# A change to a kernel

A Trainium2 kernel in raw Bass. Each change is traced through the code before it is run; then its result is given, and at the end why.

## The inputs

From the reference program:

~~~python
kernel_name = 'mk_seq_postln_d1_jaxref_r8_9f6494'
_drawn_inputs = setup_inputs
def setup_inputs(seed: int=0):
    np.random.seed(seed)
    _w = jnp.asarray
    def _L0_attn_setup():
        import jax, jax.numpy as jnp
        import numpy as np
        import math
        DIM = 128
        NUM_HEADS = 16
        HEAD_DIM = DIM // NUM_HEADS
        BATCH = 4
        SEQ = 512
        def _feature_map(x, R):
            x = x / math.sqrt(HEAD_DIM)
            proj = jnp.einsum('bhnd,dm->bhnm', x, R)
            sq_norm = jnp.sum(x * x, axis=-1, keepdims=True)
            return jnp.exp(proj - 0.5 * sq_norm)
        key = jax.random.key(seed)
        ks = jax.random.split(key, 10)
        s = 1.0 / math.sqrt(DIM)
        return {'x': jax.random.normal(ks[0], (BATCH, SEQ, DIM), dtype=jnp.float32), 'Wq': jax.random.normal(ks[1], (DIM, DIM), dtype=jnp.float32) * s, 'bq': jax.random.normal(ks[2], (DIM,), dtype=jnp.float32) * 0.01, 'Wk': jax.random.normal(ks[3], (DIM, DIM), dtype=jnp.float32) * s, 'bk': jax.random.normal(ks[4], (DIM,), dtype=jnp.float32) * 0.01, 'Wv': jax.random.normal(ks[5], (DIM, DIM), dtype=jnp.float32) * s, 'bv': jax.random.normal(ks[6], (DIM,), dtype=jnp.float32) * 0.01, 'Wo': jax.random.normal(ks[7], (DIM, DIM), dtype=jnp.float32) * s, 'bo': jax.random.normal(ks[8], (DIM,), dtype=jnp.float32) * 0.01, 'R': jax.random.normal(ks[9], (HEAD_DIM, HEAD_DIM), dtype=jnp.float32) * 0.4}
    _L0_attn_in = _L0_attn_setup()
    def _L0_ffn_setup():
        import jax, jax.numpy as jnp
        import numpy as np
        E, H, I, K = (8, 128, 256, 2)
        B, S = (4, 256)
        key = jax.random.key(seed)
        k1, k2, k3, k4 = jax.random.split(key, 4)
        x = jax.random.normal(k1, (B, S, H), dtype=jnp.float32)
        router_w = jax.random.uniform(k2, (E, H), dtype=jnp.float32, minval=-1.0, maxval=1.0) / np.sqrt(H).astype(np.float32)
        w13 = jax.random.normal(k3, (E, H, 2 * I), dtype=jnp.float32) * 0.02
        w2 = jax.random.normal(k4, (E, I, H), dtype=jnp.float32) * 0.02
        return {'x': x, 'router_w': router_w, 'w13': w13, 'w2': w2}
    _L0_ffn_in = _L0_ffn_setup()
    _d = {'L0_attn_x': _L0_attn_in['x'], 'L0_attn_Wq': _L0_attn_in['Wq'], 'L0_attn_bq': _L0_attn_in['bq'], 'L0_attn_Wk': _L0_attn_in['Wk'], 'L0_attn_bk': _L0_attn_in['bk'], 'L0_attn_Wv': _L0_attn_in['Wv'], 'L0_attn_bv': _L0_attn_in['bv'], 'L0_attn_Wo': _L0_attn_in['Wo'], 'L0_attn_bo': _L0_attn_in['bo'], 'L0_attn_R': _L0_attn_in['R'], 'L0_ffn_router_w': _L0_ffn_in['router_w'], 'L0_ffn_w13': _L0_ffn_in['w13'], 'L0_ffn_w2': _L0_ffn_in['w2']}
    _x0 = _d['L0_attn_x']
    _d['L0_attn_x'] = jax.random.normal(jax.random.fold_in(jax.random.key(seed), 1), (32, 256, 128), dtype=_x0.dtype)
    del _x0
    return _d
def setup_inputs(seed=0):
    import zlib
    import numpy as np
    out = dict(_drawn_inputs(seed))
    spreads = {}
    factors = {'L0_attn_bq': 8.0,
     'L0_attn_bk': 8.0,
     'L0_attn_bo': 8.0,
     'L0_ffn_router_w': 8.0,
     'L0_ffn_w13': 8.0,
     'L0_ffn_w2': 8.0}
    for name, (base, spread) in spreads.items():
        noise = np.random.default_rng([zlib.crc32(name.encode()), seed]).standard_normal(out[name].shape)
        drawn = base * np.exp(spread * noise) if base else spread * noise
        out[name] = jnp.asarray(drawn.astype(out[name].dtype))
    for name, factor in factors.items():
        out[name] = (out[name] * factor).astype(out[name].dtype)
    return out
~~~

## The kernel

This version passes the check below. Parts that the changes do not touch are left out, as marked.

~~~python
from contextlib import ExitStack
import numpy as np
import concourse.bass as bass
from concourse import mybir
ALU = mybir.AluOpType
ACT = mybir.ActivationFunctionType
F32 = mybir.dt.float32
F32R = mybir.dt.float32r
BF16 = mybir.dt.bfloat16
U32 = mybir.dt.uint32
I32 = mybir.dt.int32
AX_X = mybir.AxisListType.X
P = 128
DIM = 128
HEADS = 16
HEAD_DIM = DIM // HEADS
BATCHES, SEQ = 32, 256
TOKENS = BATCHES * SEQ
EXPERTS = 8
INNER = 256
TOP_K = 2
LN_EPS = 1e-5
GT = 4
GROUPS = TOKENS // (GT * P)
TILES = TOKENS // P
HALVES = 2
HALF_GROUPS = GROUPS // HALVES
CONSTANTS = 10
PAYLOAD = 4
ROW = DIM + PAYLOAD
CHOICES = TOP_K * TOKENS
HALF_CHOICES = CHOICES // HALVES
UNROLL = 12
BLOCKS = -(-(HALF_CHOICES // P + EXPERTS - 1) // UNROLL) * UNROLL
REGION = TOKENS // HALVES + P
HALF_ROWS = EXPERTS * REGION + UNROLL * P
FILLS = HALVES * (EXPERTS + UNROLL)
TURNS = HALVES * BLOCKS // UNROLL
LEAD = 4
HALF_PAIRS = HALF_GROUPS // 2
QUADS = HALF_GROUPS // 4
FIRST_PAIRS = TURNS // 2 + 1
def moe_kernel(nc, x, weights_fold, weights_rest, w13, w2, out):
    with ExitStack() as ctx:
        def sb(name, shape, dt=F32):
            return ctx.enter_context(nc.sbuf_tensor(name, shape, dt))
        def bank(name, shape, dt=F32):
            return ctx.enter_context(nc.psum_tensor(name, shape, dt))
        def sem(name):
            return ctx.enter_context(nc.semaphore(name))
        sorted_rows = nc.dram_tensor("sorted_rows", [HALVES * HALF_ROWS, ROW], F32, kind="Internal").ap()
        expert_out = nc.dram_tensor("expert_out", [CHOICES + FILLS * P, DIM], F32, kind="Internal").ap()
        fold_s = sb("fold_s", [P, 3 * DIM + 2])
        r_s, wq_s, wk_s = (fold_s[:, n * DIM:(n + 1) * DIM] for n in range(3))
        bq_s, bk_s = fold_s[:, 3 * DIM:3 * DIM + 1], fold_s[:, 3 * DIM + 1:3 * DIM + 2]
        rest_s = sb("rest_s", [P, 6 * DIM + EXPERTS])
        wqT_s, wkT_s, wvT_s, woT_s, bv_s, bo_s = (rest_s[:, n * DIM:(n + 1) * DIM] for n in range(6))
        router_in = rest_s[:, 6 * DIM:6 * DIM + EXPERTS]
        router_s = sb("router_s", [P, EXPERTS])
        w13_s = sb("w13_s", [P, EXPERTS, 2 * INNER])
        w13_hi = sb("w13_hi", [P, EXPERTS, 2 * INNER], F32R)
        w13_lo = sb("w13_lo", [P, EXPERTS, 2 * INNER], F32R)
        w2_s = sb("w2_s", [P, EXPERTS, 2, DIM])
        ident = sb("ident", [P, P])
        head_mask = sb("head_mask", [P, HEADS, HEAD_DIM])
        neg_half_sum = sb("neg_half_sum", [P, P])
        blk_r = sb("blk_r", [P, P])
        wqrT, wkrT = sb("wqrT", [P, P]), sb("wkrT", [P, P])
        bqr, bkr = sb("bqr", [P, 1]), sb("bkr", [P, 1])
        before = sb("before", [P, P], BF16)
        ones_b = sb("ones_b", [P, P], BF16)
        bo_split = sb("bo_split", [P, GT, DIM], BF16)
        bo_rest = sb("bo_rest", [P, 2, DIM])
        iota_e = sb("iota_e", [P, EXPERTS], U32)
# ... lines 75 to 82 left out
        blk_f = sb("blk_f", [P, BLOCKS])
        blk_row_i = sb("blk_row_i", [P, HALVES, BLOCKS], I32)
        blk_row_f = sb("blk_row_f", [P, HALVES, BLOCKS])
        ones8 = sb("ones8", [P, EXPERTS])
        x_all = sb("x_all", [P, TILES, DIM])
        x_in = sb("x_in", [P, GT, DIM])
        xT = sb("xT", [P, GT * P])
        q_sq, k_sq = sb("q_sq", [P, GT * P]), sb("k_sq", [P, GT * P])
        q_feat, k_feat = sb("q_feat", [P, GT * P]), sb("k_feat", [P, GT * P])
        k_tok = sb("k_tok", [P, GT, DIM])
        v_tok = sb("v_tok", [P, GT, DIM])
        kv_den = sb("kv_den", [P, 2, DIM + HEADS])
        den = sb("den", [P, GT, HEADS])
# ... lines 96 to 149 left out
        B = [bank(f"bank{n}", [P, 512]) for n in range(8)]
        fold_in, rest_in, xg_in = sem("fold_in"), sem("rest_in"), sem("xg_in")
# ... lines 152 to 160 left out
        c_pool, c_dve, c_pe, c_act = sem("c_pool"), sem("c_dve"), sem("c_pe"), sem("c_act")
        pe_xT, pe_q, pe_k, pe_v, pe_fq, pe_fk = (sem(n) for n in ("pe_xT", "pe_q", "pe_k", "pe_v", "pe_fq", "pe_fk"))
        pe_kT, pe_kv, pe_att, pe_attT, pe_wo = (sem(n) for n in ("pe_kT", "pe_kv", "pe_att", "pe_attT", "pe_wo"))
        pe_x2T, pe_logit, pe_place = (sem(n) for n in ("pe_x2T", "pe_logit", "pe_place"))
        ac_xT, ac_q2, ac_k2, ac_fq, ac_fk, ac_kT = (sem(n) for n in ("ac_xT", "ac_q2", "ac_k2", "ac_fq", "ac_fk", "ac_kT"))
        ac_attT, ac_x2T, ac_rows, ac_exp8 = (sem(n) for n in ("ac_attT", "ac_x2T", "ac_rows", "ac_exp8"))
        dv_v, dv_kv, dv_den, dv_z, dv_att = (sem(n) for n in ("dv_v", "dv_kv", "dv_den", "dv_z", "dv_att"))
        dv_res, dv_stat, dv_mv, dv_eps, pl_rstd, dv_shift = (sem(n) for n in ("dv_res", "dv_stat", "dv_mv", "dv_eps", "pl_rstd", "dv_shift"))
        dv_top, dv_idx, dv_gap, dv_cho, dv_both = (sem(n) for n in ("dv_top", "dv_idx", "dv_gap", "dv_cho", "dv_both"))
        dv_sum, dv_wd, dv_wd2, dv_w1, dv_pay = (sem(n) for n in ("dv_sum", "dv_wd", "dv_wd2", "dv_w1", "dv_pay"))
        dv_place, dv_pick, dv_slot = (sem(n) for n in ("dv_place", "dv_pick", "dv_slot"))
        tb, fill_ready, table_ready = sem("tb"), sem("fill_ready"), sem("table_ready")
        d_xT, d_h, d_hT, d_y = (sem(n) for n in ("d_xT", "d_h", "d_hT", "d_y"))
# ... lines 174 to 176 left out
        def x_group(n):
            return x_all[:, n * GT:(n + 1) * GT, :].rearrange("p (h t) d -> p h t d", h=2)
        def live(g):
            return not isinstance(g, int) or 0 <= g < GROUPS
        def first(g):
            return isinstance(g, int) and g == 0
        def bc(ap, axis, shape):
            return ap.unsqueeze(axis).to_broadcast(shape)
        def constants_stand(eng):
            eng.wait_ge(c_dve, CONSTANTS)
        def known(eng, value):
            return value if isinstance(value, int) else eng.compute_val(value)
        def stage_a_turns(eng, turn):
            def straight(lo, hi, h):
                for i in range(lo, hi):
                    turn(i, h, i % 2)
            def pairs(lo, hi, h):
                with eng.Fori(lo, hi, 2) as i:
                    turn(i, h, lo % 2)
                    turn(i + 1, h, (lo + 1) % 2)
# ... lines 197 to 218 left out
            def load_groups(lo, hi):
                with sp.Fori(lo, hi) as n:
                    group = x_tok[bass.ds(n, 1)].rearrange("n p h t d -> (n p) h t d")
                    constants_stand(sp)
                    sp.wait_ge(pe_xT, n)
                    sp.dma_start(x_in_v, group).then_inc(xg_in, 16)
            def fill(h):
                sp.wait_ge(fill_ready, h + 1)
                for s in scattered:
                    sp.wait_ge(s, (h + 1) * (16 * HALF_CHOICES // P // 2))
                starts = nc.values_load_multi_w_load_instructions(
                    fill_at[0:1, h, :], (mybir.EngineType.SP,), min_val=0, max_val=HALVES * HALF_ROWS - P,
                    skip_runtime_bounds_check_because="a region has a block's rows to spare")[1]
                for e in range(EXPERTS):
                    sp.dma_start(sorted_rows[bass.ds(starts[e], P), :], fill_rows[:, h * EXPERTS + e, :]
                                 ).then_inc(filled[h], 16)
# ... lines 235 to 244 left out
            def load_pair(b, g, again):
                if again is not None:
                    read = known(sp, again)
                    constants_stand(sp)
                    sp.wait_ge(f_add, read)
                src = pair[g] if isinstance(g, int) else \
                    pair[bass.ds(g, 1)].rearrange("n p h e -> (n p) h e")
                sp.dma_start(pair_in[:, b, :, :, :].rearrange("p h a b -> p h (a b)"), src
                             ).then_inc(pair_loaded[b], 16)
# ... lines 254 to 323 left out
            def turn(i, h, par):
                c, d = i - 2, i - 3
                def scatter(t, k):
                    pool.indirect_dma_start(
                        out=sorted_rows[:, :],
                        out_offset=bass.IndirectOffsetOnAxis(
                            ap=slots[:, 1 - par, t, k:k + 1], axis=0),
                        in_=rows_now[:, 1 - par, t, :],
                        in_offset=None).then_inc(scattered[1 - par], 16)
                if live(c):
                    pool.wait_ge(dv_eps, c + 1)
                    nc.gpsimd.tensor_tensor(rstd[:, :], var_eps[:, :], minus_half[:, :], ALU.pow).then_inc(pl_rstd, 1)
                if live(d):
                    ready = known(pool, d + 1)
                    constants_stand(pool)
                    pool.wait_ge(dv_slot, ready)
                    pool.wait_ge(dv_pay, ready)
                    for t in range(GT):
                        scatter(t, 0)
                        scatter(t, 1)
            pool.wait_ge(c_dve, CONSTANTS)
            stage_a_turns(pool, turn)
            def inverse_std(b, g, again):
                if again is not None:
                    pool.wait_ge(f_fin, again)
                pool.wait_ge(f_eps, g + 1)
                nc.gpsimd.tensor_tensor(rstd2[:, b, :], var_eps2[:, b, :], minus_half[:, :],
                                        ALU.pow).then_inc(f_rstd, 1)
# ... lines 352 to 371 left out
            pool.wait_ge(f_fin, HALF_GROUPS)
            with pool.Fori(QUADS, 2 * QUADS) as q:
                for b in range(4):
                    inverse_std(b, 4 * q + b, 4 * q + b - 3)
        @block.scalar
        def _(act):
            act.wait_ge(c_pe, 2)
            nc.scalar.activation(wqrT[:, :], B[0][:, 0:P], ACT.Copy).then_inc(c_act, 1)
            nc.scalar.activation(wkrT[:, :], B[1][:, 0:P], ACT.Copy).then_inc(c_act, 1)
            nc.scalar.activation(bqr[:, :], B[0][:, P:P + 1], ACT.Copy).then_inc(c_act, 1)
            nc.scalar.activation(bkr[:, :], B[1][:, P:P + 1], ACT.Copy).then_inc(c_act, 1)
            act.wait_ge(rest_in, 16)
            nc.scalar.activation(router_s[:, :], router_in, ACT.Copy, scale=2.0).then_inc(c_act, 1)
            act.wait_ge(c_act, 5)
            def round_weights(experts):
                for e in experts:
                    nc.scalar.activation(w13_hi[:, e, :], w13_s[:, e, :], ACT.Copy, scale=2.0).then_inc(w13_h, 1)
            def turn(i, h, par):
                n, a, b, c = i + 1, i, i - 1, i - 2
                if live(a):
                    act.wait_ge(pe_q, a + 1)
                    nc.scalar.activation(q_sq[:, :], B[1][:, :], ACT.Square, bias=bq_s[:, :]).then_inc(ac_q2, 1)
                if live(b):
                    act.wait_ge(pe_kT, b + 1)
                    nc.scalar.activation(k_tok[:, :, :], B[3][:, :].rearrange("p (t d) -> p t d", t=GT),
                                         ACT.Copy).then_inc(ac_kT, 1)
                if live(a):
                    act.wait_ge(pe_k, a + 1)
                    nc.scalar.activation(k_sq[:, :], B[2][:, :], ACT.Square, bias=bk_s[:, :]).then_inc(ac_k2, 1)
                if live(c):
                    act.wait_ge(dv_shift, c + 1)
                    if not (isinstance(c, int) and c < 2):
                        act.wait_ge(scattered[par], (c - par) * (8 * TOP_K * GT))
                    for t in range(GT):
                        st = nc.scalar.activation(rows_now[:, par, t, 0:DIM], resid[:, t, :], ACT.Identity,
                                                  bias=shift[:, t:t + 1], scale=rstd[:, t:t + 1])
                    st.then_inc(ac_rows, 1)
                if live(a):
                    act.wait_ge(pe_fq, a + 1)
                    if not first(a):
                        act.wait_ge(pe_att, a)
                    nc.scalar.activation(q_feat[:, :], B[1][:, :], ACT.Exp, bias=bqr[:, :]).then_inc(ac_fq, 1)
                if live(c):
                    act.wait_ge(pe_x2T, c + 1)
                    nc.scalar.activation(x2T[:, :, :], B[6][:, :].rearrange("p (t d) -> p t d", t=GT),
                                         ACT.Copy).then_inc(ac_x2T, 1)
                if live(a):
                    act.wait_ge(pe_fk, a + 1)
                    nc.scalar.activation(k_feat[:, :], B[2][:, :], ACT.Exp, bias=bkr[:, :]).then_inc(ac_fk, 1)
                if live(b):
                    act.wait_ge(pe_attT, b + 1)
                    nc.scalar.activation(attnT[:, :, :], B[4][:, :].rearrange("p (t d) -> p t d", t=GT),
                                         ACT.Copy).then_inc(ac_attT, 1)
                if live(n):
                    act.wait_ge(pe_xT, n + 1)
                    nc.scalar.activation(xT[:, :], B[0][:, :], ACT.Copy).then_inc(ac_xT, 1)
                if live(c):
                    act.wait_ge(dv_gap, c + 1)
                    nc.scalar.activation(exp8[:, :, :], gap8[:, :, :], ACT.Exp).then_inc(ac_exp8, 1)
                if isinstance(i, int) and 0 <= i < 4:
                    act.wait_ge(w13_in, 16)
                    round_weights(range(i * EXPERTS // 4, (i + 1) * EXPERTS // 4))
            stage_a_turns(act, turn)
            def silu(j, u):
                act.wait_ge(d_h, j + 1)
                nc.scalar.activation(silu_g[:, u % 2, :], B[u % 2][:, 0:INNER], ACT.Silu).then_inc(d_silu, 1)
            def hidden_out(j, u):
                act.wait_ge(d_hT, j + 1)
                nc.scalar.activation(hiddenT[:, u % 2, :], B[2 + u % 2][:, 0:INNER], ACT.Copy).then_inc(d_hTc, 1)
            def round_x(j, u):
                act.wait_ge(d_xT, j + 1)
                nc.scalar.activation(blk_xT_hi[:, u % 2, :], B[4 + u % 2][:, 0:P], ACT.Copy).then_inc(d_xTh, 1)
# ... lines 444 to 485 left out
        def _(dve):
# ... lines 487 to 499 left out
            nc.vector.scalar_tensor_tensor(blk_r[:, :], r_s[:, :], float(HEAD_DIM) ** -0.5, hm,
                                           ALU.mult, ALU.mult).then_inc(c_dve, 1)
            dve.wait_ge(rest_in, 16)
            nc.vector.tensor_copy(bo_split[0:1, :, :], bc(bo_s[0:1, :], 1, [1, GT, DIM])).then_inc(c_dve, 1)
            dve.wait_ge(c_dve, 12)
            nc.vector.tensor_tensor(bo_rest[0:1, 0, :], bo_s[0:1, :], bo_split[0:1, 0, :],
                                    ALU.subtract).then_inc(c_dve, 1)
            dve.wait_ge(c_dve, 13)
            nc.vector.tensor_copy(bo_split[32:33, :, :], bc(bo_rest[0:1, 0, :], 1, [1, GT, DIM])).then_inc(c_dve, 1)
            dve.wait_ge(c_dve, 14)
            nc.vector.tensor_copy(bo_rest[32:33, 0, :], bo_rest[0:1, 0, :]).then_inc(c_dve, 1)
            dve.wait_ge(c_dve, 15)
            nc.vector.tensor_tensor(bo_rest[32:33, 1, :], bo_rest[32:33, 0, :], bo_split[32:33, 0, :],
                                    ALU.subtract).then_inc(c_dve, 1)
            dve.wait_ge(c_dve, 16)
            nc.vector.tensor_copy(bo_split[64:65, :, :], bc(bo_rest[32:33, 1, :], 1, [1, GT, DIM])).then_inc(c_dve, 1)
            grouped = [P, GT, HEADS, HEAD_DIM]
            def turn(i, h, par):
                a, b, c, d = i, i - 1, i - 2, i - 3
                if live(c):
                    dve.wait_ge(pe_wo, c + 1)
                    if isinstance(c, int) and c < 3:
                        dve.wait_ge(x_in_a, 16 * 3)
                    else:
                        dve.wait_ge(x_in_b, 16 * (GROUPS - 3))
                    nc.vector.tensor_tensor(resid[:, :, :], B[5][:, :].rearrange("p (t d) -> p t d", t=GT),
                                            x_all[:, bass.ds(c * GT, GT), :], ALU.add).then_inc(dv_res, 1)
# ... lines 527 to 553 left out
                            slots[:, 1 - par, :, :].rearrange("p t k -> p k t"),
                            picked[:, :, :, :], AX_X, ALU.add).then_inc(dv_slot, 1)
                if live(c):
                    dve.wait_ge(pl_rstd, c + 1)
                    nc.vector.scalar_tensor_tensor(shift[:, :], meanvar[:, :, 0], -1.0, rstd[:, :],
                                                   ALU.mult, ALU.mult).then_inc(dv_shift, 1)
                if live(b):
                    dve.wait_ge(pe_kv, b + 1)
                    nc.vector.tensor_tensor(
                        kv_den[:, :, 0:DIM], B[3][:, 0:2 * DIM].rearrange("p (a d) -> p a d", a=2),
                        bc(hm, 1, [P, 2, DIM]), ALU.mult).then_inc(dv_kv, 1)
                if live(a):
                    dve.wait_ge(pe_v, a + 1)
                    nc.vector.tensor_tensor(v_tok[:, :, :], B[0][:, :].rearrange("p (t d) -> p t d", t=GT),
                                            bc(bv_s[:, :], 1, [P, GT, DIM]), ALU.add).then_inc(dv_v, 1)
                if live(b):
                    dve.wait_ge(pe_att, b + 1)
                    att = [B[4 + m][:, 0:2 * (DIM + HEADS)].rearrange("p (t d) -> p t d", t=2) for m in range(2)]
                    for m in range(2):
                        st = nc.vector.tensor_scalar(den[:, 2 * m:2 * m + 2, :], att[m][:, :, DIM:DIM + HEADS],
                                                     1e-8, None, ALU.add)
                    st.then_inc(dv_den, 1)
                    dve.wait_ge(dv_den, b + 1)
                    nc.vector.reciprocal(zrec[:, :, :], den[:, :, :]).then_inc(dv_z, 1)
                    dve.wait_ge(dv_z, b + 1)
                    for m in range(2):
                        st = nc.vector.tensor_tensor(
                            attn[:, 2 * m:2 * m + 2, :].rearrange("p t (h e) -> p t h e", h=HEADS),
                            att[m][:, :, 0:DIM].rearrange("p t (h e) -> p t h e", h=HEADS),
                            bc(zrec[:, 2 * m:2 * m + 2, :], 3, [P, 2, HEADS, HEAD_DIM]), ALU.mult)
                    st.then_inc(dv_att, 1)
                if live(c):
                    constants_stand(dve)
                    dve.wait_ge(pe_logit, c + 1)
                    for t in range(GT):
                        st = nc.vector.max(top8[:, t, :], B[7][:, t * EXPERTS:(t + 1) * EXPERTS])
                    st.then_inc(dv_top, 1)
                    constants_stand(dve)
# ... lines 592 to 595 left out
                    nc.vector.tensor_tensor(gap8[:, :, :], top8[:, :, :], top8[:, :, 0:1].to_broadcast([P, GT, 8]),
                                            ALU.subtract).then_inc(dv_gap, 1)
                    dve.wait_ge(dv_idx, c + 1)
                    nc.vector.tensor_tensor(
# ... lines 600 to 614 left out
                    nc.vector.tensor_copy(pay[:, :, DIM + 1:DIM + 2], idx8[:, :, 1:2])
                    dve.wait_ge(dv_wd2, c + 1)
                    nc.vector.reciprocal(pay[:, :, DIM + 2:DIM + 3], wden2[:, :].unsqueeze(2)).then_inc(dv_w1, 1)
                    dve.wait_ge(dv_w1, c + 1)
                    nc.vector.scalar_tensor_tensor(pay[:, :, DIM + 3:DIM + 4], exp8[:, :, 1:2], -1.0,
                                                   pay[:, :, DIM + 2:DIM + 3], ALU.add, ALU.mult).then_inc(dv_pay, 1)
                if isinstance(i, int) and i == GROUPS:
                    table_counts(0)
                    table_blocks(0)
                if isinstance(i, int) and 0 <= i < 4:
                    for e in range(i * EXPERTS // 4, (i + 1) * EXPERTS // 4):
                        dve.wait_ge(w13_h, e + 1)
                        nc.vector.scalar_tensor_tensor(w13_lo[:, e, :], w13_s[:, e, :], 2.0,
                                                       w13_hi[:, e, :].bitcast(F32),
                                                       ALU.mult, ALU.subtract).then_inc(w13_l, 1)
            def table_counts(h):
                n = 9 * h
                ends = place[:, (h + 1) * (HALF_GROUPS + 1) - 1, GT, :]
                nc.vector.tensor_copy(fill_at[:, h, :], ends).then_inc(fill_ready, 1)
                nc.vector.tensor_tensor(count_f[:, :], ends, region_f[:, h, :], ALU.subtract).then_inc(tb, 1)
                dve.wait_ge(tb, n + 1)
                nc.vector.tensor_scalar(count_i[:, :], count_f[:, :], float(P - 1), None, ALU.add).then_inc(tb, 1)
                dve.wait_ge(tb, n + 2)
                nc.vector.tensor_scalar(nblk_i[:, :], count_i[:, :], P.bit_length() - 1, None,
                                        ALU.arith_shift_right).then_inc(tb, 1)
                dve.wait_ge(tb, n + 3)
                nc.vector.tensor_copy(nblk_f[:, :], nblk_i[:, :]).then_inc(tb, 1)
                dve.wait_ge(tb, n + 4)
                nc.vector.tensor_tensor_scan(end_f[:, :], ones8[:, :], nblk_f[:, :], 0.0,
                                             ALU.mult, ALU.add).then_inc(tb, 1)
                nc.vector.tensor_scalar(skip_f[:, :], nblk_f[:, :], -float(P), float(REGION),
                                        ALU.mult, ALU.add).then_inc(tb, 1)
            def table_blocks(h):
                n = 9 * h
                dve.wait_ge(tb, n + 6)
                shape = [P, BLOCKS, EXPERTS]
                nc.vector.tensor_tensor(past[:, :, :], bc(end_f[:, :], 1, shape), bc(blk_f[:, :], 2, shape),
                                        ALU.is_le).then_inc(tb, 1)
                dve.wait_ge(tb, n + 7)
                nc.vector.tensor_tensor(past_skip[:, :, :], past[:, :, :], bc(skip_f[:, :], 1, shape),
                                        ALU.mult).then_inc(tb, 1)
                mine = slice(h * BLOCKS, (h + 1) * BLOCKS)
                nc.vector.tensor_reduce(blk_expert[:, mine], past[:, :, :], AX_X, ALU.add)
                dve.wait_ge(tb, n + 8)
                nc.vector.tensor_reduce(blk_skip[:, :], past_skip[:, :, :], AX_X, ALU.add).then_inc(tb, 1)
                dve.wait_ge(tb, n + 9)
                nc.vector.tensor_scalar(blk_expert_i[:, LEAD + h * BLOCKS:LEAD + (h + 1) * BLOCKS], blk_expert[:, mine], float(EXPERTS - 1), None, ALU.min)
                nc.vector.tensor_tensor(blk_row[:, mine], blk_skip[:, :], blk_row_f[:, h, :],
                                        ALU.add).then_inc(table_ready, 1)
            stage_a_turns(dve, turn)
            def xT_copy(j, u):
                dve.wait_ge(d_xTh, j + 1)
                nc.vector.tensor_tensor(blk_xT_lo[:, u % 2, :], B[4 + u % 2][:, 0:P],
                                        blk_xT_hi[:, u % 2, :].bitcast(F32), ALU.subtract).then_inc(d_xTc, 1)
            def gate_up(j, u):
                dve.wait_ge(d_silu, j + 1)
                nc.vector.tensor_tensor(hidden[:, u % 2, :], silu_g[:, u % 2, :], B[u % 2][:, INNER:2 * INNER],
                                        ALU.mult).then_inc(d_mul, 1)
            def weigh(j, u, again):
                dve.wait_ge(d_y, j + 1)
                if again is not None:
                    dve.wait_ge(blk_stored[u], again)
                nc.vector.scalar_tensor_tensor(blk_out[:, u, :], B[6 + u % 2][:, 0:DIM], blk_w[:, u:u + 1],
                                               blk_in[:, u, 0:DIM], ALU.mult, ALU.add).then_inc(d_yw, 1)
# ... lines 679 to 694 left out
            def pair_sum(b, g, loads, half):
                if half == 0:
                    dve.wait_ge(pair_loaded[b], 16 * loads)
                pr = pair_in[:, b, half, :, :].rearrange("p t (k d) -> p t k d", k=TOP_K)
                st = nc.vector.tensor_tensor(x_all[:, bass.ds(g * GT + 2 * half, 2), :],
                                             pr[:, :, 0, :], pr[:, :, 1, :], ALU.add)
                if half == 1:
                    st.then_inc(f_add, 1)
            def pair_stats(b, g, half):
                if half == 0:
                    added = known(dve, g + 1)
                    constants_stand(dve)
                    dve.wait_ge(f_add, added)
                mine = x_all[:, bass.ds(g * GT + 2 * half, 2), :]
                for t in range(2):
                    st = nc.vector.bn_stats(stats2[:, b, 2 * half + t, :], mine[:, t, :])
                if half == 1:
                    st.then_inc(f_stat, 1)
            def pair_var(b, g):
                measured = known(dve, g + 1)
                constants_stand(dve)
                dve.wait_ge(f_stat, measured)
                for t in range(GT):
                    st = nc.vector.bn_aggr(meanvar2[:, b, t, :], stats2[:, b, t, :])
                st.then_inc(f_mv, 1)
                dve.wait_ge(f_mv, g + 1)
                nc.vector.tensor_scalar(var_eps2[:, b, :], meanvar2[:, b, :, 1], LN_EPS, None,
                                        ALU.add).then_inc(f_eps, 1)
            def pair_shift(b, g):
                dve.wait_ge(f_rstd, g + 1)
                nc.vector.scalar_tensor_tensor(shift2[:, b, :], meanvar2[:, b, :, 0], -1.0, rstd2[:, b, :],
                                               ALU.mult, ALU.mult).then_inc(f_shift, 1)
# ... lines 727 to 780 left out
            def quad_turn(q, start):
                for b in range(4):
                    g = 4 * q + b
                    for half in range(2):
                        pair_sum(b, g, HALF_PAIRS + q - QUADS + 1 if b < 2 else q - QUADS + 1, half)
                    for half in range(2):
                        pair_stats(b, g, half)
                    if not (start and b == 0):
                        pair_shift((b - 1) % 4, g - 1)
                    pair_var(b, g)
# ... lines 791 to 795 left out
        def _(pe):
            pe.wait_ge(c_dve, 11)
            nc.tensor.matmul(B[0][:, 0:P], wq_s[:, :], blk_r[:, :], start=True, stop=True)
            nc.tensor.matmul(B[0][:, P:P + 1], blk_r[:, :], bq_s[:, :], start=True, stop=True).then_inc(c_pe, 1)
            nc.tensor.matmul(B[1][:, 0:P], wk_s[:, :], blk_r[:, :], start=True, stop=True)
            nc.tensor.matmul(B[1][:, P:P + 1], blk_r[:, :], bk_s[:, :], start=True, stop=True).then_inc(c_pe, 1)
            pe.wait_ge(c_act, 5)
            pe.wait_ge(c_dve, 17)
            def turn(i, h, par):
                n, a, b, c, d = i + 1, i, i - 1, i - 2, i - 3
                if live(a):
                    pe.wait_ge(ac_xT, a + 1)
                    if not first(a):
                        pe.wait_ge(ac_fq, a)
                    nc.tensor.matmul(B[1][:, :], wqT_s[:, :], xT[:, :], start=True, stop=True).then_inc(pe_q, 1)
                if live(b):
                    pe.wait_ge(ac_fk, b + 1)
                    if not first(b):
                        pe.wait_ge(dv_kv, b)
                    for t in range(GT):
                        mm = nc.tensor.transpose(B[3][:, t * P:(t + 1) * P], k_feat[:, t * P:(t + 1) * P], ident[:, :])
                    mm.then_inc(pe_kT, 1)
                if live(d):
                    pe.wait_ge(dv_both, d + 1)
                    at = 64
                    nc.tensor.matmul(B[7][:, at:at + GT * EXPERTS], before[:, :],
                                     either[:, :, :].rearrange("p t e -> p (t e)"), start=True, stop=False,
                                     skip_group_check=True)
                    for t in range(GT):
                        lo = (t + 1) * EXPERTS
                        mm = nc.tensor.matmul(B[7][:, at + lo:at + (GT + 1) * EXPERTS], ones_b[:, :],
                                              either[:, 0:GT - t, :].rearrange("p t e -> p (t e)"),
                                              start=False, stop=(t == GT - 1), skip_group_check=True)
                    mm.then_inc(pe_place, 1)
                if live(a):
                    if not first(a):
                        pe.wait_ge(ac_fk, a)
                    nc.tensor.matmul(B[2][:, :], wkT_s[:, :], xT[:, :], start=True, stop=True).then_inc(pe_k, 1)
                if live(b):
                    pe.wait_ge(ac_kT, b + 1)
                    pe.wait_ge(dv_v, b + 1)
                    for m in range(2):
                        for t in range(2):
                            mm = nc.tensor.matmul(B[3][:, m * DIM:(m + 1) * DIM], k_tok[:, 2 * m + t, :],
                                                  v_tok[:, 2 * m + t, :], start=(t == 0), stop=(t == 1))
                    mm.then_inc(pe_kv, 1)
                if live(a):
                    pe.wait_ge(ac_q2, a + 1)
                    nc.tensor.matmul(B[1][:, :], wqrT[:, :], xT[:, :], start=True, stop=False)
                    nc.tensor.matmul(B[1][:, :], neg_half_sum[:, :], q_sq[:, :], start=False, stop=True).then_inc(pe_fq, 1)
                    for t in range(GT):
                        mm = nc.tensor.matmul(B[0][:, t * P:(t + 1) * P], xT[:, t * P:(t + 1) * P], wvT_s[:, :],
                                              start=True, stop=True)
                    mm.then_inc(pe_v, 1)
                if live(b):
                    pe.wait_ge(ac_fq, b + 1)
                    pe.wait_ge(dv_kv, b + 1)
                    if not first(b):
                        pe.wait_ge(ac_attT, b)
                        pe.wait_ge(dv_res, b)
                    for t in range(GT):
                        mm = nc.tensor.matmul(B[4 + t // 2][:, (t % 2) * (DIM + HEADS):(t % 2 + 1) * (DIM + HEADS)],
                                              q_feat[:, t * P:(t + 1) * P], kv_den[:, t // 2, :], start=True, stop=True)
                    mm.then_inc(pe_att, 1)
                if live(c):
                    pe.wait_ge(ac_rows, c + 1)
                    if not first(c):
                        pe.wait_ge(ac_x2T, c)
                    for t in range(GT):
                        mm = nc.tensor.transpose(B[6][:, t * P:(t + 1) * P], rows_now[:, par, t, 0:DIM], ident[:, :])
                    mm.then_inc(pe_x2T, 1)
                if live(a):
                    pe.wait_ge(ac_k2, a + 1)
                    nc.tensor.matmul(B[2][:, :], wkrT[:, :], xT[:, :], start=True, stop=False)
                    nc.tensor.matmul(B[2][:, :], neg_half_sum[:, :], k_sq[:, :], start=False, stop=True).then_inc(pe_fk, 1)
                if live(b):
                    pe.wait_ge(dv_att, b + 1)
                    for t in range(GT):
                        mm = nc.tensor.transpose(B[4][:, t * P:(t + 1) * P], attn[:, t, :], ident[:, :])
                    mm.then_inc(pe_attT, 1)
                if live(n):
                    pe.wait_ge(xg_in, 16 * (n + 1))
                    if live(a):
                        pe.wait_ge(dv_v, a + 1)
                    for t in range(GT):
                        mm = nc.tensor.transpose(B[0][:, t * P:(t + 1) * P], x_in[:, t, :], ident[:, :])
                    mm.then_inc(pe_xT, 1)
                if live(c):
                    pe.wait_ge(ac_x2T, c + 1)
# ... lines 885 to 899 left out
            def experts_of(lo, count):
                return nc.values_load_multi_w_load_instructions(
                    blk_expert_i[0:1, bass.ds(lo + LEAD, count)], (mybir.EngineType.PE,),
                    min_val=0, max_val=EXPERTS - 1,
                    skip_runtime_bounds_check_because="the table holds a count of experts, at most the last")[1]
            def xT_blk(i, u, start):
                j = i * UNROLL + u
                pe.wait_ge(blk_loaded[u], 16 * (i + 1))
                if not start:
                    pe.wait_ge(d_xTc, j - 1)
                nc.tensor.transpose(B[4 + u % 2][:, 0:P], blk_in[:, u, 0:DIM], ident[:, :]).then_inc(d_xT, 1)
            def up(j, u, e, start):
                pe.wait_ge(d_xTc, j + 1)
                if not start:
                    pe.wait_ge(d_mul, j - 1)
                parts = [(blk_xT_hi, w13_hi), (blk_xT_hi, w13_lo), (blk_xT_lo, w13_hi)]
                for n, (rows, weights) in enumerate(parts):
                    mm = nc.tensor.matmul(B[u % 2][:, :], rows[:, u % 2, :],
                                          weights[:, bass.ds(e, 1), :].rearrange("p a i -> p (a i)"),
                                          start=(n == 0), stop=(n == 2))
                mm.then_inc(d_h, 1)
            def hidT(j, u, start):
                pe.wait_ge(d_mul, j + 1)
                if not start:
                    pe.wait_ge(d_hTc, j - 1)
                for c in range(2):
                    mm = nc.tensor.transpose(B[2 + u % 2][:, c * P:(c + 1) * P], hidden[:, u % 2, c * P:(c + 1) * P],
                                             ident[:, :])
                mm.then_inc(d_hT, 1)
            def down(j, u, e, start):
                pe.wait_ge(d_hTc, j + 1)
                if not start:
                    pe.wait_ge(d_yw, j - 1)
                for c in range(2):
                    mm = nc.tensor.matmul(B[6 + u % 2][:, 0:DIM], hiddenT[:, u % 2, c * P:(c + 1) * P],
                                          w2_s[:, bass.ds(e, 1), c, :].rearrange("p a d -> p (a d)"),
                                          start=(c == 0), stop=(c == 1))
                mm.then_inc(d_y, 1)
# ... lines 938 to 970 left out
def kernel(**inputs):
# ... lines 972 to 992 left out
    for name, a in laid.items():
        a = _np.ascontiguousarray(a)
        arrays[f"in_{name}"] = a
        args.append(nc.dram_tensor(f"in_{name}", a.shape, _mybir.dt.from_np(a.dtype), kind="ExternalInput").ap())
    args.append(nc.dram_tensor("out_0", (BATCHES, SEQ, DIM), _mybir.dt.float32, kind="ExternalOutput").ap())
# ... lines 998 to 1001 left out
~~~

## The check

Each version is built for the chip and then run in the instruction-level simulator with its race detector on. The run must end, and the outputs must be finite and agree with the reference within bounds. A version can fail by a data race, a semaphore race, a deadlock, NaN or inf, wrong values, a read of memory that it has not written, or a refusal by the build. The simulator fills memory that was never written with NaN and refuses most reads of bytes that still belong to an earlier tile.

## Change 1, to the kernel above

~~~diff
--- before.py
+++ after.py
@@ -37,6 +37,7 @@
 FILLS = HALVES * (EXPERTS + UNROLL)
 TURNS = HALVES * BLOCKS // UNROLL
 LEAD = 4
+Q, K, V, QR, KR = range(5)
 HALF_PAIRS = HALF_GROUPS // 2
 QUADS = HALF_GROUPS // 4
 FIRST_PAIRS = TURNS // 2 + 1
@@ -54,7 +55,7 @@
         r_s, wq_s, wk_s = (fold_s[:, n * DIM:(n + 1) * DIM] for n in range(3))
         bq_s, bk_s = fold_s[:, 3 * DIM:3 * DIM + 1], fold_s[:, 3 * DIM + 1:3 * DIM + 2]
         rest_s = sb("rest_s", [P, 6 * DIM + EXPERTS])
-        wqT_s, wkT_s, wvT_s, woT_s, bv_s, bo_s = (rest_s[:, n * DIM:(n + 1) * DIM] for n in range(6))
+        woT_s, bv_s, bo_s = (rest_s[:, n * DIM:(n + 1) * DIM] for n in range(3, 6))
         router_in = rest_s[:, 6 * DIM:6 * DIM + EXPERTS]
         router_s = sb("router_s", [P, EXPERTS])
         w13_s = sb("w13_s", [P, EXPERTS, 2 * INNER])
@@ -65,7 +66,8 @@
         head_mask = sb("head_mask", [P, HEADS, HEAD_DIM])
         neg_half_sum = sb("neg_half_sum", [P, P])
         blk_r = sb("blk_r", [P, P])
-        wqrT, wkrT = sb("wqrT", [P, P]), sb("wkrT", [P, P])
+        proj_hi = sb("proj_hi", [P, 5, DIM], F32R)
+        proj_lo = sb("proj_lo", [P, 5, DIM], F32R)
         bqr, bkr = sb("bqr", [P, 1]), sb("bkr", [P, 1])
         before = sb("before", [P, P], BF16)
         ones_b = sb("ones_b", [P, P], BF16)
@@ -86,7 +88,8 @@
         ones8 = sb("ones8", [P, EXPERTS])
         x_all = sb("x_all", [P, TILES, DIM])
         x_in = sb("x_in", [P, GT, DIM])
-        xT = sb("xT", [P, GT * P])
+        xT_hi = sb("xT_hi", [P, GT * P], F32R)
+        xT_lo = sb("xT_lo", [P, GT * P], F32R)
         q_sq, k_sq = sb("q_sq", [P, GT * P]), sb("k_sq", [P, GT * P])
         q_feat, k_feat = sb("q_feat", [P, GT * P]), sb("k_feat", [P, GT * P])
         k_tok = sb("k_tok", [P, GT, DIM])
@@ -164,7 +167,7 @@
         pe_x2T, pe_logit, pe_place = (sem(n) for n in ("pe_x2T", "pe_logit", "pe_place"))
         ac_xT, ac_q2, ac_k2, ac_fq, ac_fk, ac_kT = (sem(n) for n in ("ac_xT", "ac_q2", "ac_k2", "ac_fq", "ac_fk", "ac_kT"))
         ac_attT, ac_x2T, ac_rows, ac_exp8 = (sem(n) for n in ("ac_attT", "ac_x2T", "ac_rows", "ac_exp8"))
-        dv_v, dv_kv, dv_den, dv_z, dv_att = (sem(n) for n in ("dv_v", "dv_kv", "dv_den", "dv_z", "dv_att"))
+        dv_xT, dv_v, dv_kv, dv_den, dv_z, dv_att = (sem(n) for n in ("dv_xT", "dv_v", "dv_kv", "dv_den", "dv_z", "dv_att"))
         dv_res, dv_stat, dv_mv, dv_eps, pl_rstd, dv_shift = (sem(n) for n in ("dv_res", "dv_stat", "dv_mv", "dv_eps", "pl_rstd", "dv_shift"))
         dv_top, dv_idx, dv_gap, dv_cho, dv_both = (sem(n) for n in ("dv_top", "dv_idx", "dv_gap", "dv_cho", "dv_both"))
         dv_sum, dv_wd, dv_wd2, dv_w1, dv_pay = (sem(n) for n in ("dv_sum", "dv_wd", "dv_wd2", "dv_w1", "dv_pay"))
@@ -375,14 +378,16 @@
                     inverse_std(b, 4 * q + b, 4 * q + b - 3)
         @block.scalar
         def _(act):
+            act.wait_ge(rest_in, 16)
+            nc.scalar.activation(proj_hi[:, Q:V + 1, :], rest_s[:, 0:3 * DIM].rearrange("p (n d) -> p n d", n=3),
+                                 ACT.Copy).then_inc(c_act, 1)
+            nc.scalar.activation(router_s[:, :], router_in, ACT.Copy, scale=2.0).then_inc(c_act, 1)
             act.wait_ge(c_pe, 2)
-            nc.scalar.activation(wqrT[:, :], B[0][:, 0:P], ACT.Copy).then_inc(c_act, 1)
-            nc.scalar.activation(wkrT[:, :], B[1][:, 0:P], ACT.Copy).then_inc(c_act, 1)
+            nc.scalar.activation(proj_hi[:, QR, :], B[0][:, 0:P], ACT.Copy).then_inc(c_act, 1)
+            nc.scalar.activation(proj_hi[:, KR, :], B[1][:, 0:P], ACT.Copy).then_inc(c_act, 1)
             nc.scalar.activation(bqr[:, :], B[0][:, P:P + 1], ACT.Copy).then_inc(c_act, 1)
             nc.scalar.activation(bkr[:, :], B[1][:, P:P + 1], ACT.Copy).then_inc(c_act, 1)
-            act.wait_ge(rest_in, 16)
-            nc.scalar.activation(router_s[:, :], router_in, ACT.Copy, scale=2.0).then_inc(c_act, 1)
-            act.wait_ge(c_act, 5)
+            act.wait_ge(c_act, 6)
             def round_weights(experts):
                 for e in experts:
                     nc.scalar.activation(w13_hi[:, e, :], w13_s[:, e, :], ACT.Copy, scale=2.0).then_inc(w13_h, 1)
@@ -424,7 +429,7 @@
                                          ACT.Copy).then_inc(ac_attT, 1)
                 if live(n):
                     act.wait_ge(pe_xT, n + 1)
-                    nc.scalar.activation(xT[:, :], B[0][:, :], ACT.Copy).then_inc(ac_xT, 1)
+                    nc.scalar.activation(xT_hi[:, :], B[0][:, :], ACT.Copy).then_inc(ac_xT, 1)
                 if live(c):
                     act.wait_ge(dv_gap, c + 1)
                     nc.scalar.activation(exp8[:, :, :], gap8[:, :, :], ACT.Exp).then_inc(ac_exp8, 1)
@@ -513,9 +518,16 @@
                                     ALU.subtract).then_inc(c_dve, 1)
             dve.wait_ge(c_dve, 16)
             nc.vector.tensor_copy(bo_split[64:65, :, :], bc(bo_rest[32:33, 1, :], 1, [1, GT, DIM])).then_inc(c_dve, 1)
-            grouped = [P, GT, HEADS, HEAD_DIM]
+            dve.wait_ge(c_act, 1)
+            nc.vector.tensor_tensor(proj_lo[:, Q:V + 1, :], rest_s[:, 0:3 * DIM].rearrange("p (n d) -> p n d", n=3),
+                                    proj_hi[:, Q:V + 1, :].bitcast(F32), ALU.subtract).then_inc(c_dve, 1)
+            dve.wait_ge(c_act, 6)
+            nc.vector.tensor_tensor(proj_lo[:, QR, :], B[0][:, 0:P], proj_hi[:, QR, :].bitcast(F32),
+                                    ALU.subtract).then_inc(c_dve, 1)
+            nc.vector.tensor_tensor(proj_lo[:, KR, :], B[1][:, 0:P], proj_hi[:, KR, :].bitcast(F32),
+                                    ALU.subtract).then_inc(c_dve, 1)
             def turn(i, h, par):
-                a, b, c, d = i, i - 1, i - 2, i - 3
+                n, a, b, c, d = i + 1, i, i - 1, i - 2, i - 3
                 if live(c):
                     dve.wait_ge(pe_wo, c + 1)
                     if isinstance(c, int) and c < 3:
@@ -557,6 +569,8 @@
                     dve.wait_ge(pl_rstd, c + 1)
                     nc.vector.scalar_tensor_tensor(shift[:, :], meanvar[:, :, 0], -1.0, rstd[:, :],
                                                    ALU.mult, ALU.mult).then_inc(dv_shift, 1)
+                if isinstance(i, int) and i == GROUPS:
+                    table_counts(0)
                 if live(b):
                     dve.wait_ge(pe_kv, b + 1)
                     nc.vector.tensor_tensor(
@@ -582,6 +596,12 @@
                             att[m][:, :, 0:DIM].rearrange("p t (h e) -> p t h e", h=HEADS),
                             bc(zrec[:, 2 * m:2 * m + 2, :], 3, [P, 2, HEADS, HEAD_DIM]), ALU.mult)
                     st.then_inc(dv_att, 1)
+                if isinstance(i, int) and i == GROUPS:
+                    table_blocks(0)
+                if live(n):
+                    dve.wait_ge(ac_xT, n + 1)
+                    nc.vector.tensor_tensor(xT_lo[:, :], B[0][:, :], xT_hi[:, :].bitcast(F32),
+                                            ALU.subtract).then_inc(dv_xT, 1)
                 if live(c):
                     constants_stand(dve)
                     dve.wait_ge(pe_logit, c + 1)
@@ -618,9 +638,6 @@
                     dve.wait_ge(dv_w1, c + 1)
                     nc.vector.scalar_tensor_tensor(pay[:, :, DIM + 3:DIM + 4], exp8[:, :, 1:2], -1.0,
                                                    pay[:, :, DIM + 2:DIM + 3], ALU.add, ALU.mult).then_inc(dv_pay, 1)
-                if isinstance(i, int) and i == GROUPS:
-                    table_counts(0)
-                    table_blocks(0)
                 if isinstance(i, int) and 0 <= i < 4:
                     for e in range(i * EXPERTS // 4, (i + 1) * EXPERTS // 4):
                         dve.wait_ge(w13_h, e + 1)
@@ -799,15 +816,21 @@
             nc.tensor.matmul(B[0][:, P:P + 1], blk_r[:, :], bq_s[:, :], start=True, stop=True).then_inc(c_pe, 1)
             nc.tensor.matmul(B[1][:, 0:P], wk_s[:, :], blk_r[:, :], start=True, stop=True)
             nc.tensor.matmul(B[1][:, P:P + 1], blk_r[:, :], bk_s[:, :], start=True, stop=True).then_inc(c_pe, 1)
-            pe.wait_ge(c_act, 5)
-            pe.wait_ge(c_dve, 17)
+            pe.wait_ge(c_act, 6)
+            pe.wait_ge(c_dve, 20)
+            def project(bank, which, stop=True):
+                parts = [(proj_hi, xT_hi), (proj_lo, xT_hi), (proj_hi, xT_lo)]
+                for p, (weights, moving) in enumerate(parts):
+                    mm = nc.tensor.matmul(B[bank][:, :], weights[:, which, :], moving[:, :],
+                                          start=(p == 0), stop=(stop and p == 2))
+                return mm
             def turn(i, h, par):
                 n, a, b, c, d = i + 1, i, i - 1, i - 2, i - 3
                 if live(a):
-                    pe.wait_ge(ac_xT, a + 1)
+                    pe.wait_ge(dv_xT, a + 1)
                     if not first(a):
                         pe.wait_ge(ac_fq, a)
-                    nc.tensor.matmul(B[1][:, :], wqT_s[:, :], xT[:, :], start=True, stop=True).then_inc(pe_q, 1)
+                    project(1, Q).then_inc(pe_q, 1)
                 if live(b):
                     pe.wait_ge(ac_fk, b + 1)
                     if not first(b):
@@ -815,6 +838,10 @@
                     for t in range(GT):
                         mm = nc.tensor.transpose(B[3][:, t * P:(t + 1) * P], k_feat[:, t * P:(t + 1) * P], ident[:, :])
                     mm.then_inc(pe_kT, 1)
+                if live(a):
+                    if not first(a):
+                        pe.wait_ge(ac_fk, a)
+                    project(2, K).then_inc(pe_k, 1)
                 if live(d):
                     pe.wait_ge(dv_both, d + 1)
                     at = 64
@@ -827,10 +854,6 @@
                                               either[:, 0:GT - t, :].rearrange("p t e -> p (t e)"),
                                               start=False, stop=(t == GT - 1), skip_group_check=True)
                     mm.then_inc(pe_place, 1)
-                if live(a):
-                    if not first(a):
-                        pe.wait_ge(ac_fk, a)
-                    nc.tensor.matmul(B[2][:, :], wkT_s[:, :], xT[:, :], start=True, stop=True).then_inc(pe_k, 1)
                 if live(b):
                     pe.wait_ge(ac_kT, b + 1)
                     pe.wait_ge(dv_v, b + 1)
@@ -841,11 +864,13 @@
                     mm.then_inc(pe_kv, 1)
                 if live(a):
                     pe.wait_ge(ac_q2, a + 1)
-                    nc.tensor.matmul(B[1][:, :], wqrT[:, :], xT[:, :], start=True, stop=False)
+                    project(1, QR, stop=False)
                     nc.tensor.matmul(B[1][:, :], neg_half_sum[:, :], q_sq[:, :], start=False, stop=True).then_inc(pe_fq, 1)
                     for t in range(GT):
-                        mm = nc.tensor.matmul(B[0][:, t * P:(t + 1) * P], xT[:, t * P:(t + 1) * P], wvT_s[:, :],
-                                              start=True, stop=True)
+                        tile = slice(t * P, (t + 1) * P)
+                        for p, (rows, weights) in enumerate([(xT_hi, proj_hi), (xT_hi, proj_lo), (xT_lo, proj_hi)]):
+                            mm = nc.tensor.matmul(B[0][:, tile], rows[:, tile], weights[:, V, :],
+                                                  start=(p == 0), stop=(p == 2))
                     mm.then_inc(pe_v, 1)
                 if live(b):
                     pe.wait_ge(ac_fq, b + 1)
@@ -866,7 +891,7 @@
                     mm.then_inc(pe_x2T, 1)
                 if live(a):
                     pe.wait_ge(ac_k2, a + 1)
-                    nc.tensor.matmul(B[2][:, :], wkrT[:, :], xT[:, :], start=True, stop=False)
+                    project(2, KR, stop=False)
                     nc.tensor.matmul(B[2][:, :], neg_half_sum[:, :], k_sq[:, :], start=False, stop=True).then_inc(pe_fk, 1)
                 if live(b):
                     pe.wait_ge(dv_att, b + 1)
~~~

### Trace

1. The diff in order.
 - Names `Q, K, V, QR, KR = range(5)`.
 - `wqT_s, wkT_s, wvT_s` go; `woT_s, bv_s, bo_s` come from `range(3, 6)`.
 - `wqrT, wkrT` become `proj_hi`, `proj_lo`, [128, 5, 128] F32R; `xT` becomes `xT_hi`, `xT_lo`, [128, 512] F32R. Semaphore `dv_xT` is new.
 - ACT prologue: `proj_hi` 0..2 and `router_s` first, then QR, KR, `bqr`, `bkr` from B[0] and B[1]; `c_act` ends at 6.
 - ACT turn writes `xT_hi`.
 - DVE prologue: three `proj_lo` writes, `c_dve` to 20; `grouped` goes; `n` is added.
 - DVE turn: `table_counts(0)` and `table_blocks(0)` move earlier; a new subtract writes `xT_lo` and increments `dv_xT`.
 - PE: waits become 6 and 20; `project` issues three matmuls; `pe_q` waits on `dv_xT`; the K projection moves before the placement matmuls; V takes three matmuls per tile.

2. Slices. `rest_s` holds columns n*128. `range(3, 6)` gives woT 384, bv 512, bo 640, as before. `rest_s[:, 0:3 * DIM]` viewed as [128, 3, 128] puts wqT, wkT, wvT at 0, 1, 2, which are `Q`, `K`, `V`. The slice `Q:V + 1` is 0:3. Shapes agree on both sides of the copy and the subtract.

3. Removed names. No printed line still uses `wqT_s`, `wkT_s`, `wvT_s`, `wqrT`, `wkrT`, `xT` or `grouped` after the diff. Parts of the DVE turn are left out, so their use of `grouped` cannot be seen; the printed attention code spells its shapes out.

4. ACT prologue counts. `c_act`: proj_hi 1, router 2, QR 3, KR 4, bqr 5, bkr 6. ACT is strict FIFO. The DVE's `wait_ge(c_act, 1)` therefore covers proj_hi Q..V, and its `wait_ge(rest_in, 16)` above covers the other input. PE's `wait_ge(c_act, 6)` covers router_s and the biases.

5. Can the prologue lock? PE needs `c_dve` 11. The DVE's increment 11 is `blk_r`, because the next line but one waits for 12 after one more increment; it stands before any wait on `c_act`. PE then gives `c_pe` 2 without needing ACT. ACT first waits `rest_in`, which the DVE also needed without ACT's help. The issue of that DMA is left out, but ACT's block begins at the printed waits and does not issue it. ACT reaches 6, and the DVE adds 18 behind `c_act` 1, then 19 and 20 behind `c_act` 6, to the 17 (`wait_ge(c_dve, 16)` precedes the 17th). PE waits 20. No cycle.

6. PSUM in the prologue. Does the DVE read B[0] beside ACT's read, which the Trainium skill on PSUM counts as a collision even read against read? The DVE's B[0] and B[1] reads stand behind `dve.wait_ge(c_act, 6)`, after ACT's last read of either bank. PE's next write to these banks is behind `c_dve` 20. ACT's next read of B[0] follows `pe_xT` 1, later still. Closed in both directions.

7. First trip, i = -1, n = 0. PE waits `xg_in` 16, transposes into B[0], `pe_xT` = 1. ACT waits 1, writes `xT_hi`, `ac_xT` = 1. DVE waits `ac_xT` 1, reads B[0] and `xT_hi`, writes `xT_lo`, `dv_xT` = 1. At i = 0 PE waits `dv_xT` 1 before `project(1, Q)`. Both halves are written; `xT_hi` is ordered through ACT and then DVE, as `gate_up` orders PE's bank through `d_silu`.

8. Middle trip, i = 5, n = 6, a = 5. ACT overwrites `xT_hi` for group 6 after `pe_xT` 7. Readers of group 5's value: PE's Q, K, QR, V and KR matmuls, all before those transposes, and the skill on the tensor engine states that matmuls complete in program order. The other reader is the DVE's subtract for group 5, with `dv_xT` 6, which PE waited on at the top of turn 5 before `pe_xT` 7. `xT_lo` is overwritten after `ac_xT` 7, itself behind `pe_xT` 7, so its matmul readers are done.

9. B[0] in that trip. PE's V matmuls write it after `dv_xT` 6, so the new read of the transposes has ended. The next transposes wait `dv_v` 6. Those are group 6's bytes, read by ACT then DVE in sequence through `ac_xT`. PE writes B[0] again only in turn 6, behind `dv_xT` 7. No overlap remains.

10. Could the DVE's new wait block the ring in turn 5? It needs `ac_xT` 7. ACT reaches that after `pe_attT` 5, which needs `dv_att` 5, and that increment precedes the new wait. PE's transposes need `dv_v` 6, also earlier in the DVE turn, and `xg_in` 112, whose load needs `pe_xT` 6. PE's items in between include `ac_rows` 4, which ACT gives after `dv_shift` 4, and `ac_k2` 6 after `pe_k` 6. All lie before the new wait. ACT's `dv_gap` wait stands after its xT copy, so the DVE may come later to `dv_gap`. No cycle.

11. Last trips. At i = 14, n = 15 is the last subtract; at i = 15, n = 16 is not live, on ACT, PE and DVE alike. `dv_xT` ends at 16 and PE waits 16 at a = 15. The loop bounds in `stage_a_turns` are left out, but ACT, PE and DVE use the same helper.

12. K moved forward. It waits `ac_fk` a, and for b live the transpose above already waited `ac_fk` b + 1 = a. B[2] is free: `k_feat` has been read out. `k_sq` for a is rewritten after `pe_k` a+1, past PE's earlier `pe_fk`. The placement in B[7] keeps its `dv_both` wait, and ACT's next consumer order, q_sq, kT, k_sq, matches.

13. Tables moved. At i = 16, half 0's end is place slot 8, the end of its eight groups, written about six turns before. `tb` goes 1 to 6 in `table_counts(0)` and to 9 in `table_blocks(0)`, whose waits 6, 7, 8, 9 are unchanged and met by the same engine. `fill_ready` rises a little earlier, but SP still waits for the scatters before filling. The printed code between the two calls writes none of `end_f`, `skip_f`, `nblk_f`.

14. Accumulation and types. `project(1, QR, stop=False)` starts at p = 0; the `neg_half_sum` matmul has start=False, stop=True. V opens and closes each 128-column group before the next, so clearing the bank's bits costs nothing; earlier data stay. Each new matmul pairs F32R with F32R, N 512 or 128 within one bank. Producers write F32R outputs, as `w13_hi` and `w13_lo` do. Each subtract has at most one PSUM input, and SBUF starts are all partition 0.

15. Values. hi*hi + lo*hi + hi*lo is present for each projection, QR and KR included, since B[0] and B[1] still hold the exact products when `proj_lo` is formed. The dropped lo*lo is second order. Router choices could flip on near-ties; the skill gives no F32R mantissa width, so a small risk stays. The FFN already uses the same split.

16. Weighing. Growth is 6 KiB per partition. The riskiest new access is the DVE's second read of B[0] with `xT_hi`; `pe.wait_ge(dv_xT, a + 1)` closes it against PE and `dve.wait_ge(ac_xT, n + 1)` against ACT. The forecast is a pass, with rounding at router ties as the main doubt.

Verdict before the run: it passes the check (chance of passing: 88 in 100).

### Result

The version passed the check.

## Why change 1 passed

A near version failed with a data race:

~~~text
PsumBankConflict: PSUM bank conflict (core 0): DVE READ(bank0) and the earlier Activation READ(bank0) both use PSUM bank 0, partitions 0-31, and nothing orders them: the earlier instruction is Activation instruction #5 and engine DVE is only synchronized with Activation instructions through #3.
Prior Instruction I-1965 : ACT Activation out=[dt.float32@bqr_set:[[1, 128], [1, 1]]] in=[dt.float32@bank0_set+128:[[512, 128], [1, 1]], 0, 1, 0] func=ActivationFunctionType.Copy  update:S[c_act]++1
[cut]
~~~

From that version to this one:

~~~diff
--- before.py
+++ after.py
@@ -56,5 +56,5 @@
         bq_s, bk_s = fold_s[:, 3 * DIM:3 * DIM + 1], fold_s[:, 3 * DIM + 1:3 * DIM + 2]
         rest_s = sb("rest_s", [P, 6 * DIM + EXPERTS])
-        wqT_s, wkT_s, wvT_s, woT_s, bv_s, bo_s = (rest_s[:, n * DIM:(n + 1) * DIM] for n in range(6))
+        woT_s, bv_s, bo_s = (rest_s[:, n * DIM:(n + 1) * DIM] for n in range(3, 6))
         router_in = rest_s[:, 6 * DIM:6 * DIM + EXPERTS]
         router_s = sb("router_s", [P, EXPERTS])
@@ -522,8 +522,7 @@
             nc.vector.tensor_tensor(proj_lo[:, Q:V + 1, :], rest_s[:, 0:3 * DIM].rearrange("p (n d) -> p n d", n=3),
                                     proj_hi[:, Q:V + 1, :].bitcast(F32), ALU.subtract).then_inc(c_dve, 1)
-            dve.wait_ge(c_act, 3)
+            dve.wait_ge(c_act, 6)
             nc.vector.tensor_tensor(proj_lo[:, QR, :], B[0][:, 0:P], proj_hi[:, QR, :].bitcast(F32),
                                     ALU.subtract).then_inc(c_dve, 1)
-            dve.wait_ge(c_act, 4)
             nc.vector.tensor_tensor(proj_lo[:, KR, :], B[1][:, 0:P], proj_hi[:, KR, :].bitcast(F32),
                                     ALU.subtract).then_inc(c_dve, 1)
~~~

The easiest place to break is the DVE prologue. The QR subtract reads `B[0][:, 0:P]` while ACT's `bqr` copy reads `B[0][:, P:P + 1]`: different columns, same bank. The ACT increments are `proj_hi` Q..V 1, `router_s` 2, QR 3, KR 4, `bqr` 5, `bkr` 6.

The near version stood at `dve.wait_ge(c_act, 3)`. That covers the `proj_hi` QR data but not the later bank read. The message names ACT #5 with output `bqr`, reading `bank0_set+128`, and a DVE synchronized only through #3. The part shown does not print the DVE instruction; in the code, the bank 0 read that stands behind only the wait for 3 is the QR subtract.

The rule is in the message and in the Trainium skill's page on PSUM: two engines on one bank and quadrant must be ordered, even read against read. `dve.wait_ge(c_act, 6)` puts the QR subtract after `bqr` and the KR subtract after `bkr`. The near version's wait for 4 left `bkr` (6) unordered with the KR read of bank 1 in the same way; not run as a separate case.

Inside the turn, the DVE's subtract from bank 0 waits `ac_xT`, which rises after ACT's read. PE reaches its V matmuls only past `pe.wait_ge(dv_xT, a + 1)`, and the next transposes wait `dv_v`.

On a chip. No chip run of this version is shown, and a pass in the simulator leaves that open.

The trace in hindsight. Step 6 decided it: it names the read-against-read collision and closes it with the wait for 6. Step 4's counts 1 to 6 recount correctly.

One step has false words. Step 5 says "the next line but one waits for 12"; after `blk_r` come `dve.wait_ge(rest_in, 16)` and the `bo_split` copy, so it is the third statement. The count of 11 stands.

Steps 3 and 13 lean partly on left-out `turn` lines, step 5 on the DVE's left-out opening, step 11 on `stage_a_turns`. Step 16 ranks the turn's read of B[0] as riskiest, while the near run broke in the prologue. The result settles step 15's doubt about router ties for the checked inputs. The growth of 9216 - 3072 = 6144 bytes is right.

To carry over. When a second engine starts reading a PSUM bank, order it against every access the first engine makes to that bank and quadrant, including small reads of other columns that come later than the data it needs.
